# Attention pipeline rebalanced: slot depths of the gather, score and top-k rings, the order of stages on PE, ACT and Pool, and the timetable of side matmuls

A Trainium2 kernel in raw Bass, reviewed for correctness before it was run.

## The reference

~~~python
import numpy as np
import jax
import jax.numpy as jnp
def _softmax(x, axis=-1):
    return jax.nn.softmax(x, axis=axis)
def _gelu(x):
    return jax.nn.gelu(x, approximate=True)
def _silu(x):
    return jax.nn.silu(x)
def _sigmoid(x):
    return jax.nn.sigmoid(x)
def _layernorm(x, axis=-1, eps=1e-05):
    m = jnp.mean(x, axis=axis, keepdims=True)
    v = jnp.var(x, axis=axis, keepdims=True)
    return (x - m) / jnp.sqrt(v + eps)
def _scatter_add(tgt, idx, src, axis=0):
    return tgt.at[idx].add(src)
def _segment_sum(src, seg, n):
    return jax.ops.segment_sum(src, seg, n)
kernel_name = 'mk_hybrid_d1_jaxref_r8_ffb089'
def setup_inputs(seed: int=0):
    np.random.seed(seed)
    _w = jnp.asarray
    def _L0_attn_a_setup():
        import jax, jax.numpy as jnp
        import numpy as np
        DEPTH, DIM, H, DH, MKV, TOPK = (2, 128, 16, 64, 32, 64)
        INNER = H * DH
        FFD = 4 * DIM
        SCALE = DH ** (-0.5)
        EPS = 1e-05
        def layer_norm(x, g, b):
            mu = x.mean(-1, keepdims=True)
            var = ((x - mu) ** 2).mean(-1, keepdims=True)
            return (x - mu) * jax.lax.rsqrt(var + EPS) * g + b
        def attn_block(x, wq, wk, wv, mk, mv, pre, post, wo, bo):
            b, n, _ = x.shape
            q = (x @ wq).reshape(b, n, H, DH).transpose(0, 2, 1, 3)
            k = (x @ wk).reshape(b, n, H, DH).transpose(0, 2, 1, 3)
            v = (x @ wv).reshape(b, n, H, DH).transpose(0, 2, 1, 3)
            mk_b = jnp.broadcast_to(mk[None], (b, H, MKV, DH))
            mv_b = jnp.broadcast_to(mv[None], (b, H, MKV, DH))
            k = jnp.concatenate([mk_b, k], axis=2)
            v = jnp.concatenate([mv_b, v], axis=2)
            dots = jnp.einsum('bhid,bhjd->bhij', q, k) * SCALE
            dots = jnp.einsum('bhij,hk->bkij', dots, pre)
            neg = -jnp.finfo(dots.dtype).max
            j = n + MKV
            causal = jnp.arange(n)[:, None] + MKV < jnp.arange(j)[None, :]
            dots = jnp.where(causal[None, None], neg, dots)
            vk = jax.lax.top_k(dots, TOPK)[0][..., -1:]
            dots = jnp.where(dots < vk, neg, dots)
            attn = jax.nn.softmax(dots, axis=-1)
            attn = jnp.einsum('bhij,hk->bkij', attn, post)
            out = jnp.einsum('bhij,bhjd->bhid', attn, v)
            out = out.transpose(0, 2, 1, 3).reshape(b, n, INNER)
            return out @ wo + bo
        def ff_block(x, w1, b1, w2, b2):
            return jax.nn.gelu(x @ w1 + b1, approximate=False) @ w2 + b2
        key = jax.random.key(seed)
        ks = jax.random.split(key, 16)
        s = 0.02
        inp = {'x': jax.random.normal(ks[0], (4, 128, DIM), jnp.float32), 'ln1_g': jnp.ones((DEPTH, DIM), jnp.float32), 'ln1_b': jnp.zeros((DEPTH, DIM), jnp.float32), 'wq': jax.random.normal(ks[1], (DEPTH, DIM, INNER), jnp.float32) * s, 'wk': jax.random.normal(ks[2], (DEPTH, DIM, INNER), jnp.float32) * s, 'wv': jax.random.normal(ks[3], (DEPTH, DIM, INNER), jnp.float32) * s, 'mem_k': jax.random.normal(ks[4], (DEPTH, H, MKV, DH), jnp.float32), 'mem_v': jax.random.normal(ks[5], (DEPTH, H, MKV, DH), jnp.float32), 'pre_proj': jax.random.normal(ks[6], (DEPTH, H, H), jnp.float32), 'post_proj': jax.random.normal(ks[7], (DEPTH, H, H), jnp.float32), 'wo': jax.random.normal(ks[8], (DEPTH, INNER, DIM), jnp.float32) * s, 'bo': jnp.zeros((DEPTH, DIM), jnp.float32), 'ln2_g': jnp.ones((DEPTH, DIM), jnp.float32), 'ln2_b': jnp.zeros((DEPTH, DIM), jnp.float32), 'w1': jax.random.normal(ks[9], (DEPTH, DIM, FFD), jnp.float32) * s, 'b1': jnp.zeros((DEPTH, FFD), jnp.float32), 'w2': jax.random.normal(ks[10], (DEPTH, FFD, DIM), jnp.float32) * s, 'b2': jnp.zeros((DEPTH, DIM), jnp.float32)}
        return inp
    _L0_attn_a_in = _L0_attn_a_setup()
    def _L0_attn_b_setup():
        import jax, jax.numpy as jnp
        import numpy as np
        N_HEADS = 16
        def _heads(x, h):
            B, T, D = x.shape
            return x.reshape(B, T, h, D // h).transpose(0, 2, 1, 3)
        def _reference_tuple_inner(x, Wq, Wk, Wv, Wo, Wg, bg):
            h = N_HEADS
            q = _heads(x @ Wq.T, h)
            k = _heads(x @ Wk.T, h)
            v = _heads(x @ Wv.T, h)
            g = _heads(jax.nn.sigmoid(x @ Wg.T + bg), h)
            qf = jax.nn.softplus(q) * (g + 1e-06)
            kf = jax.nn.softplus(k)
            kv = kf[..., :, None] * v[..., None, :]
            kv_cum = jnp.cumsum(kv, axis=2)
            z_cum = jnp.cumsum(kf, axis=2)
            num = jnp.einsum('bhtd,bhtde->bhte', qf, kv_cum)
            den = jnp.einsum('bhtd,bhtd->bht', qf, z_cum) + 1e-06
            out = num / den[..., None]
            B, _, T, dh = out.shape
            out = out.transpose(0, 2, 1, 3).reshape(B, T, h * dh)
            out = out @ Wo.T
            return (out, kv_cum[:, :, -1], z_cum[:, :, -1])
        key = jax.random.key(seed)
        B, T, D = (1, 256, 128)
        ks = jax.random.split(key, 7)
        s = 0.02
        return {'x': jax.random.normal(ks[0], (B, T, D), jnp.float32), 'Wq': jax.random.normal(ks[1], (D, D), jnp.float32) * s, 'Wk': jax.random.normal(ks[2], (D, D), jnp.float32) * s, 'Wv': jax.random.normal(ks[3], (D, D), jnp.float32) * s, 'Wo': jax.random.normal(ks[4], (D, D), jnp.float32) * s, 'Wg': jax.random.normal(ks[5], (D, D), jnp.float32) * s, 'bg': jax.random.normal(ks[6], (D,), jnp.float32) * s}
    _L0_attn_b_in = _L0_attn_b_setup()
    def _L0_ffn_setup():
        import jax, jax.numpy as jnp
        import numpy as np
        DIM = 128
        NUM_EXPERTS = 8
        HIDDEN = 512
        CAP_FACTOR = 2.0
        B, S = (4, 256)
        key = jax.random.key(seed)
        ks = jax.random.split(key, 6)
        scale_r = 1.0 / np.sqrt(DIM)
        scale_1 = 1.0 / np.sqrt(DIM)
        scale_2 = 1.0 / np.sqrt(HIDDEN)
        return {'x': jax.random.normal(ks[0], (B, S, DIM), dtype=jnp.float32), 'router_w': jax.random.uniform(ks[1], (NUM_EXPERTS, DIM), jnp.float32, -scale_r, scale_r), 'w1': jax.random.uniform(ks[2], (NUM_EXPERTS, DIM, HIDDEN), jnp.float32, -scale_1, scale_1), 'b1': jax.random.uniform(ks[3], (NUM_EXPERTS, HIDDEN), jnp.float32, -scale_1, scale_1), 'w2': jax.random.uniform(ks[4], (NUM_EXPERTS, HIDDEN, DIM), jnp.float32, -scale_2, scale_2), 'b2': jax.random.uniform(ks[5], (NUM_EXPERTS, DIM), jnp.float32, -scale_2, scale_2)}
    _L0_ffn_in = _L0_ffn_setup()
    _d = {'L0_attn_a_x': _L0_attn_a_in['x'], 'L0_attn_a_ln1_g': _L0_attn_a_in['ln1_g'], 'L0_attn_a_ln1_b': _L0_attn_a_in['ln1_b'], 'L0_attn_a_wq': _L0_attn_a_in['wq'], 'L0_attn_a_wk': _L0_attn_a_in['wk'], 'L0_attn_a_wv': _L0_attn_a_in['wv'], 'L0_attn_a_mem_k': _L0_attn_a_in['mem_k'], 'L0_attn_a_mem_v': _L0_attn_a_in['mem_v'], 'L0_attn_a_pre_proj': _L0_attn_a_in['pre_proj'], 'L0_attn_a_post_proj': _L0_attn_a_in['post_proj'], 'L0_attn_a_wo': _L0_attn_a_in['wo'], 'L0_attn_a_bo': _L0_attn_a_in['bo'], 'L0_attn_a_ln2_g': _L0_attn_a_in['ln2_g'], 'L0_attn_a_ln2_b': _L0_attn_a_in['ln2_b'], 'L0_attn_a_w1': _L0_attn_a_in['w1'], 'L0_attn_a_b1': _L0_attn_a_in['b1'], 'L0_attn_a_w2': _L0_attn_a_in['w2'], 'L0_attn_a_b2': _L0_attn_a_in['b2'], 'L0_attn_b_Wq': _L0_attn_b_in['Wq'], 'L0_attn_b_Wk': _L0_attn_b_in['Wk'], 'L0_attn_b_Wv': _L0_attn_b_in['Wv'], 'L0_attn_b_Wo': _L0_attn_b_in['Wo'], 'L0_attn_b_Wg': _L0_attn_b_in['Wg'], 'L0_attn_b_bg': _L0_attn_b_in['bg'], 'L0_ffn_router_w': _L0_ffn_in['router_w'], 'L0_ffn_w1': _L0_ffn_in['w1'], 'L0_ffn_b1': _L0_ffn_in['b1'], 'L0_ffn_w2': _L0_ffn_in['w2'], 'L0_ffn_b2': _L0_ffn_in['b2']}
    _x0 = _d['L0_attn_a_x']
    _d['L0_attn_a_x'] = jax.random.normal(jax.random.fold_in(jax.random.key(seed), 1), (16, 256, 128), dtype=_x0.dtype)
    del _x0
    return _d
def reference(L0_attn_a_x, L0_attn_a_ln1_g, L0_attn_a_ln1_b, L0_attn_a_wq, L0_attn_a_wk, L0_attn_a_wv, L0_attn_a_mem_k, L0_attn_a_mem_v, L0_attn_a_pre_proj, L0_attn_a_post_proj, L0_attn_a_wo, L0_attn_a_bo, L0_attn_a_ln2_g, L0_attn_a_ln2_b, L0_attn_a_w1, L0_attn_a_b1, L0_attn_a_w2, L0_attn_a_b2, L0_attn_b_Wq, L0_attn_b_Wk, L0_attn_b_Wv, L0_attn_b_Wo, L0_attn_b_Wg, L0_attn_b_bg, L0_ffn_router_w, L0_ffn_w1, L0_ffn_b1, L0_ffn_w2, L0_ffn_b2):
    def _L0_attn_a_ref(x, ln1_g, ln1_b, wq, wk, wv, mem_k, mem_v, pre_proj, post_proj, wo, bo, ln2_g, ln2_b, w1, b1, w2, b2):
        import jax, jax.numpy as jnp
        import numpy as np
        DEPTH, DIM, H, DH, MKV, TOPK = (2, 128, 16, 64, 32, 64)
        INNER = H * DH
        FFD = 4 * DIM
        SCALE = DH ** (-0.5)
        EPS = 1e-05
        def layer_norm(x, g, b):
            mu = x.mean(-1, keepdims=True)
            var = ((x - mu) ** 2).mean(-1, keepdims=True)
            return (x - mu) * jax.lax.rsqrt(var + EPS) * g + b
        def attn_block(x, wq, wk, wv, mk, mv, pre, post, wo, bo):
            b, n, _ = x.shape
            q = (x @ wq).reshape(b, n, H, DH).transpose(0, 2, 1, 3)
            k = (x @ wk).reshape(b, n, H, DH).transpose(0, 2, 1, 3)
            v = (x @ wv).reshape(b, n, H, DH).transpose(0, 2, 1, 3)
            mk_b = jnp.broadcast_to(mk[None], (b, H, MKV, DH))
            mv_b = jnp.broadcast_to(mv[None], (b, H, MKV, DH))
            k = jnp.concatenate([mk_b, k], axis=2)
            v = jnp.concatenate([mv_b, v], axis=2)
            dots = jnp.einsum('bhid,bhjd->bhij', q, k) * SCALE
            dots = jnp.einsum('bhij,hk->bkij', dots, pre)
            neg = -jnp.finfo(dots.dtype).max
            j = n + MKV
            causal = jnp.arange(n)[:, None] + MKV < jnp.arange(j)[None, :]
            dots = jnp.where(causal[None, None], neg, dots)
            vk = jax.lax.top_k(dots, TOPK)[0][..., -1:]
            dots = jnp.where(dots < vk, neg, dots)
            attn = jax.nn.softmax(dots, axis=-1)
            attn = jnp.einsum('bhij,hk->bkij', attn, post)
            out = jnp.einsum('bhij,bhjd->bhid', attn, v)
            out = out.transpose(0, 2, 1, 3).reshape(b, n, INNER)
            return out @ wo + bo
        def ff_block(x, w1, b1, w2, b2):
            return jax.nn.gelu(x @ w1 + b1, approximate=False) @ w2 + b2
        for l in range(DEPTH):
            a = attn_block(layer_norm(x, ln1_g[l], ln1_b[l]), wq[l], wk[l], wv[l], mem_k[l], mem_v[l], pre_proj[l], post_proj[l], wo[l], bo[l])
            x = a + x
            f = ff_block(layer_norm(x, ln2_g[l], ln2_b[l]), w1[l], b1[l], w2[l], b2[l])
            x = f + x
        return x
    def _L0_attn_b_ref(x, Wq, Wk, Wv, Wo, Wg, bg):
        import jax, jax.numpy as jnp
        import numpy as np
        N_HEADS = 16
        def _heads(x, h):
            B, T, D = x.shape
            return x.reshape(B, T, h, D // h).transpose(0, 2, 1, 3)
        def _reference_tuple_inner(x, Wq, Wk, Wv, Wo, Wg, bg):
            h = N_HEADS
            q = _heads(x @ Wq.T, h)
            k = _heads(x @ Wk.T, h)
            v = _heads(x @ Wv.T, h)
            g = _heads(jax.nn.sigmoid(x @ Wg.T + bg), h)
            qf = jax.nn.softplus(q) * (g + 1e-06)
            kf = jax.nn.softplus(k)
            kv = kf[..., :, None] * v[..., None, :]
            kv_cum = jnp.cumsum(kv, axis=2)
            z_cum = jnp.cumsum(kf, axis=2)
            num = jnp.einsum('bhtd,bhtde->bhte', qf, kv_cum)
            den = jnp.einsum('bhtd,bhtd->bht', qf, z_cum) + 1e-06
            out = num / den[..., None]
            B, _, T, dh = out.shape
            out = out.transpose(0, 2, 1, 3).reshape(B, T, h * dh)
            out = out @ Wo.T
            return (out, kv_cum[:, :, -1], z_cum[:, :, -1])
        return _reference_tuple_inner(x, Wq, Wk, Wv, Wo, Wg, bg)[0]
    def _L0_ffn_ref(x, router_w, w1, b1, w2, b2):
        import jax, jax.numpy as jnp
        import numpy as np
        DIM = 128
        NUM_EXPERTS = 8
        HIDDEN = 512
        CAP_FACTOR = 2.0
        B, S = (4, 256)
        Bz, Sz, Dz = x.shape
        E = router_w.shape[0]
        capacity = max(1, int(Sz * CAP_FACTOR / E) + 1)
        scores = jax.nn.softmax(jnp.einsum('bsd,ed->bse', x, router_w), axis=-1)
        scores_t = jnp.swapaxes(scores, 1, 2)
        gate_vals, sel_idx = jax.lax.top_k(scores_t, capacity)
        b_idx = jnp.arange(Bz)[:, None, None]
        tokens = x[b_idx, sel_idx]
        h = jnp.einsum('becd,edh->bech', tokens, w1) + b1[None, :, None, :]
        h = jax.nn.gelu(h, approximate=False)
        y = jnp.einsum('bech,ehd->becd', h, w2) + b2[None, :, None, :]
        gated = y * gate_vals[..., None]
        out = jnp.zeros_like(x).at[b_idx, sel_idx].add(gated)
        return out
    x = L0_attn_a_x
    x = x + _L0_attn_a_ref(_layernorm(x, axis=-1), L0_attn_a_ln1_g, L0_attn_a_ln1_b, L0_attn_a_wq, L0_attn_a_wk, L0_attn_a_wv, L0_attn_a_mem_k, L0_attn_a_mem_v, L0_attn_a_pre_proj, L0_attn_a_post_proj, L0_attn_a_wo, L0_attn_a_bo, L0_attn_a_ln2_g, L0_attn_a_ln2_b, L0_attn_a_w1, L0_attn_a_b1, L0_attn_a_w2, L0_attn_a_b2)
    x = x + _L0_ffn_ref(_layernorm(x, axis=-1), L0_ffn_router_w, L0_ffn_w1, L0_ffn_b1, L0_ffn_w2, L0_ffn_b2)
    x = x + _L0_attn_b_ref(_layernorm(x, axis=-1), L0_attn_b_Wq, L0_attn_b_Wk, L0_attn_b_Wv, L0_attn_b_Wo, L0_attn_b_Wg, L0_attn_b_bg)
    x = x + _L0_ffn_ref(_layernorm(x, axis=-1), L0_ffn_router_w, L0_ffn_w1, L0_ffn_b1, L0_ffn_w2, L0_ffn_b2)
    return x
_drawn_inputs = setup_inputs
def setup_inputs(seed=0):
    import zlib
    import numpy as np
    out = dict(_drawn_inputs(seed))
    spreads = {'L0_attn_a_ln1_g': (1.0, 0.2),
     'L0_attn_a_ln1_b': (0.0, 0.1),
     'L0_attn_a_bo': (0.0, 0.1),
     'L0_attn_a_ln2_g': (1.0, 0.6),
     'L0_attn_a_ln2_b': (0.0, 0.8),
     'L0_attn_a_b1': (0.0, 0.401),
     'L0_attn_a_b2': (0.0, 0.1)}
    factors = {'L0_attn_b_Wq': 8.0,
     'L0_attn_b_Wk': 8.0,
     'L0_attn_b_Wv': 8.0,
     'L0_attn_b_Wo': 8.0,
     'L0_attn_b_Wg': 8.0,
     'L0_attn_b_bg': 64.0,
     'L0_ffn_b1': 8.0,
     'L0_ffn_b2': 6.902}
    for name, (base, spread) in spreads.items():
        noise = np.random.default_rng([zlib.crc32(name.encode()), seed]).standard_normal(out[name].shape)
        drawn = base * np.exp(spread * noise) if base else spread * noise
        out[name] = jnp.asarray(drawn.astype(out[name].dtype))
    for name, factor in factors.items():
        out[name] = (out[name] * factor).astype(out[name].dtype)
    return out
~~~

## The kernel before

This version passed the check below.

Parts that the change does not touch are left out, as marked.

~~~python
from contextlib import ExitStack
import concourse.bass as bass
from concourse import mybir
ALU = mybir.AluOpType
ACT = mybir.ActivationFunctionType
F32 = mybir.dt.float32
P = 128
B, T, D = 16, 256, 128
TT = T // P
H, DH, MKV, TOPK = 16, 64, 32, 64
DEPTH = 2
NC_H = H * DH // P
J = MKV + T
FC = 4 * D // P
ROWS = P // H
TILES = T // ROWS
HALF = TILES // TT
PAIR = 4
STEPS = 2 * PAIR
WI = [MKV + P, J]
EPS = 1e-5
MASKED = -(2.0 ** 126)
TAKEN = -3.0e38
DR, XS, ES, TS = 3, 8, 4, 3
def width(t):
    return ROWS * (t + 1) + MKV
def key_chunks(w):
    return [(j, min(P, w - j)) for j in range(0, w, P)]
class Turns:
    def __init__(self, names, banks):
        self.at = {name: n for n, name in enumerate(names)}
        self.banks = banks
    def bank(self, name):
        return self.at[name] % self.banks
    def full(self, name):
        return self.at[name] // self.banks + 1
    def free(self, name):
        return self.at[name] // self.banks
def wait(eng, sem, value):
    if value > 0:
        eng.wait_ge(sem, value)
def side_plan(av_delay):
    plan = {t: [] for t in range(TILES)}
    for n in range(4):
        plan[2 + n // 2 * 2 + av_delay].append(("av1", n))
    for h in range(H):
        plan[6 + h // 4].append(("dots1", h))
    plan[9].append(("wo1", 0))
    plan[12].append(("turn_ff", 0))
    plan[14] += [("up", 0), ("up", 1)]
    plan[16].append(("down", 0))
    for n in range(4):
        plan[18 + n // 2 * 2 + av_delay].append(("av0", n))
    plan[22].append(("wo0", 0))
    plan[22].append(("turn_qkv", 0))
    for c in range(NC_H):
        plan[24 + c // 4].append(("qk", c))
    for h in range(H):
        plan[26 + h // 8].append(("dots0", h))
    for n in range(6):
        plan[28 + n // 2].append(("v", n))
    return plan
ADD_WO1, BRING, ADD_DOWN, STATS_QKV, KMEM, ADD_WO0 = 12, 14, 18, 20, 22, 24
PLAN = side_plan(0)
ACT_PLAN = side_plan(2)
FIRST_JOBS = [("turn_qkv", 0)] + [("qk", c) for c in range(NC_H)] + [("dots0", h) for h in range(H)] \
    + [("v", n) for n in range(6)]
LAST_JOBS = [("av1", n) for n in range(4)] + [("wo1", 0), ("turn_ff", 0), ("up", 0), ("up", 1), ("down", 0)]
SIDE_BANKS = 4
def takes_bank(job):
    return not (job[0] in ("av0", "av1") and job[1] % 2)
def side_turns(jobs_of_steps):
    return Turns([(s,) + job for s, jobs in jobs_of_steps for job in jobs if takes_bank(job)], SIDE_BANKS)
def program(nc, a, out):
    with ExitStack() as ctx:
        def sb(name, shape, where=None):
            return (where or ctx).enter_context(nc.sbuf_tensor(name, shape, F32))
        def sem(name):
            return ctx.enter_context(nc.semaphore(name))
        x = sb("x", [P, B + 2, TT * D])
        ident = sb("ident", [P, P])
        minus_half = sb("minus_half", [P, TT])
        ones = sb("ones", [1, P])
# ... lines 84 to 94 left out
        banks = [ctx.enter_context(nc.psum_tensor(f"bank{i}", [P, 512], F32)) for i in range(8)]
# ... lines 96 to 103 left out
def attention(nc, a, x, ident, minus_half, ones, mv, bst, rstd, shift, vare, banks, s_load, s_set, s_diag):
    with ExitStack() as ctx:
        def sb(name, shape):
            return ctx.enter_context(nc.sbuf_tensor(name, shape, F32))
        sems = []
        def sem(name):
            s = ctx.enter_context(nc.semaphore(name))
            sems.append(s)
            return s
        wq = sb("wq", [P, DEPTH, H * DH])
# ... lines 114 to 120 left out
        bo = sb("bo", [1, DEPTH, D])
        b2 = sb("b2", [1, DEPTH, D])
        pre = sb("pre", [P, DEPTH, P])
        post = sb("post", [P, DEPTH, H * ROWS])
        own = sb("own", [P, ROWS])
        stack = sb("stack", [P, 2, DEPTH, H])
        causal = sb("causal", [P, ROWS])
        z = sb("z", [P, 2, TT * D])
        xh = sb("xh", [P, TT * D])
        xnT = sb("xnT", [P, MKV + T])
        qT = sb("qT", [P, NC_H, T])
        kmem = sb("kmem", [P, DEPTH, NC_H, MKV])
        kT = sb("kT", [P, NC_H, J])
        v = sb("v", [P, 2, 3, H * DH])
        dots = [sb(f"dots{i}", [P, H, WI[i]]) for i in range(TT)]
        gathered = sb("gathered", [P, DR, J])
        mixed = sb("mixed", [P, XS, J])
        left = sb("left", [P, 2, J])
        top = sb("top", [P, TS, TOPK])
        nmax = sb("nmax", [P, XS])
        e = sb("e", [P, ES, J])
        total = sb("total", [P, 2])
        rtotal = sb("rtotal", [P, 2])
        spost = sb("spost", [P, 2, H * ROWS])
        pT = [[sb(f"pT{i}{c}", [n, H, P]) for c, (_, n) in enumerate(key_chunks(WI[i]))] for i in range(TT)]
        oT = sb("oT", [P, NC_H, P])
        gT = sb("gT", [P, FC, T])
        mix_bank, post_bank, side_bank = banks[0:2], banks[2:4], banks[4:8]
        with nc.Block() as block:
            @block.sync
            def _(sp):
                loads = [
                    (x[:, 1:3, :].rearrange("p b (t d) -> p b t d", t=TT),
                     a["x"][0:2].rearrange("b (t p) d -> p b t d", p=P)),
                    (x[:, 3:B + 1, :].rearrange("p b (t d) -> p b t d", t=TT),
                     a["x"][2:B].rearrange("b (t p) d -> p b t d", p=P)),
                    (wq[:, :, :], a["wq"].rearrange("l p n -> p l n")),
# ... lines 158 to 164 left out
                for l in range(DEPTH):
                    loads.append((wo[:, l, :, :], a["wo"][l].rearrange("(c p) n -> p c n", p=P)))
                    loads.append((w2[:, l, :, :], a["w2"][l].rearrange("(c p) n -> p c n", p=P)))
                    loads.append((w1[:, l, :], a["w1"][l]))
                    for hh in range(2):
                        loads.append((kmem[hh * DH:(hh + 1) * DH, l, :, :],
                                      a["mem_kT"][l].rearrange("(c hh) d m -> hh d c m", hh=2)[hh]))
                for to, source in loads:
                    sp.dma_start(to, source).then_inc(s_load, 16)
                for n, name in enumerate(("pre", "post")):
                    for i in range(ROWS):
# ... lines 176 to 197 left out
            def _(dve):
# ... lines 199 to 205 left out
                for l in range(DEPTH):
                    dve.tensor_tensor(pre[:, l, :].rearrange("p (i k) -> p i k", i=ROWS),
                                      stack[:, 0, l, None, :].broadcast_to([P, ROWS, H]),
                                      own[:, :, None].broadcast_to([P, ROWS, H]), ALU.mult)
                    dve.tensor_tensor(post[:, l, :].rearrange("p (k i) -> p k i", i=ROWS),
                                      stack[:, 1, l, :, None].broadcast_to([P, H, ROWS]),
                                      own[:, None, :].broadcast_to([P, H, ROWS]), ALU.mult)
        s_gath = [sem(f"s_gath{i}") for i in range(DR)]
        s_vmem = sem("s_vmem")
        s_kmem = sem("s_kmem")
        s_mix = sem("s_mix")
        s_x = sem("s_x")
        s_masked = sem("s_masked")
        s_max = sem("s_max")
        s_dve = sem("s_dve")
        s_nmax = sem("s_nmax")
        s_e = sem("s_e")
        s_r = sem("s_r")
# ... lines 224 to 232 left out
        def run(jobs_of_steps, ln_order, tiles, x_done, x_new):
# ... lines 234 to 251 left out
            def pool_kmem(pool, s):
                if (s, "dots1", H - 1) in turns.at:
                    filled(pool, s, ("dots1", H - 1))
                pool.tensor_copy(kT[:, :, 0:MKV], kmem[:, coming[s], :, :]).then_inc(s_kmem, 1)
            def sp_vmem(sp, s):
# ... lines 257 to 269 left out
            def pe_av(pe, s, half, n, stream):
                if n % 2 == 0:
                    acquire(pe, s, (f"av{half}", n))
                b = turns.bank((s, f"av{half}", n - n % 2))
                if n == 0 and tiles:
                    wait(pe, s_p, TILES * s + (HALF if half == 0 else 0))
                if n == 0 and half == 0:
# ... lines 277 to 332 left out
            def pe_side(pe, s, name, n):
                if name == "dots1":
                    pe_dots(pe, s, 1, n)
                elif name == "dots0":
                    pe_dots(pe, s, 0, n)
                elif name == "av1":
                    pe_av(pe, s, 1, n, (s - 1) % 2)
                elif name == "av0":
                    pe_av(pe, s, 0, n, s % 2)
                elif name == "wo1":
                    pe_wo(pe, s, 1, done[s])
                elif name == "wo0":
# ... lines 345 to 357 left out
            def pe_mix(pe, n):
                w, bank = width(n % TILES), mix_bank[n % 2]
                pe.wait_ge(s_gath[n % DR], 16 * (n // DR + 1))
                wait(pe, s_x, n - 1)
                nc.tensor.matmul(bank[:, 0:w], pre[:, now[n // TILES], :], gathered[:, n % DR, 0:w],
                                 start=True, stop=True).then_inc(s_mix, 1)
            def pe_post(pe, n):
                pe.wait_ge(s_spost, n + 1)
                wait(pe, s_p, n - 1)
                for k, (j, m) in enumerate(key_chunks(width(n % TILES))):
                    last = nc.tensor.matmul(post_bank[n % 2][0:m, k * P:(k + 1) * P], e[:, n % ES, j:j + m],
                                            spost[:, n % 2, :], start=True, stop=True)
                last.then_inc(s_post, 1)
            def act_side(act, s, name, n):
                if name in ("wo0", "wo1", "down") or not takes_bank((name, n + 1)) and n % 2 == 0:
                    return
                if name in ("av0", "av1"):
                    bank, free = filled(act, s, (name, n - 1))
                    act.copy(oT[:, 2 * (n - 1):2 * (n - 1) + 4, :].rearrange("p c i -> p (c i)"), bank[:, :]) \
                       .then_inc(free, 1)
                    return
                bank, free = filled(act, s, (name, n))
                if name in ("dots0", "dots1"):
                    half = int(name[4])
                    act.copy(dots[half][:, n, :], bank[:, 0:WI[half]]).then_inc(free, 1)
# ... lines 383 to 395 left out
                elif name == "v":
                    r, m = n // 2, min(P, J - n // 2 * P)
                    act.copy(v[0:m, (s + 1) % 2, r, (n % 2) * 512:(n % 2 + 1) * 512], bank[0:m, :]).then_inc(free, 1)
            def act_copy(act, n):
                w = width(n % TILES)
                act.wait_ge(s_mix, n + 1)
                wait(act, s_r, n + 1 - XS)
                act.copy(mixed[:, n % XS, 0:w], mix_bank[n % 2][:, 0:w]).then_inc(s_x, 1)
            def act_exp(act, n):
                w = width(n % TILES)
                act.wait_ge(s_nmax, n + 1)
                if w <= TOPK:
                    wait(act, s_r, n - 1)
                    act.activation(e[:, n % ES, 0:w], mixed[:, n % XS, 0:w], ACT.Exp, bias=nmax[:, n % XS:n % XS + 1],
                                   accum_out=total[:, n % 2:n % 2 + 1]).then_inc(s_e, 1)
                else:
                    act.activation(e[:, n % ES, 0:w], mixed[:, n % XS, 0:w], ACT.Exp,
                                   bias=nmax[:, n % XS:n % XS + 1]).then_inc(s_e, 1)
            def act_probs(act, n):
                t = n % TILES
# ... lines 416 to 419 left out
                                    post_bank[n % 2][0:m, k * P:(k + 1) * P].rearrange("p (h i) -> p h i", i=ROWS))
                last.then_inc(s_p, 1)
            chain = [0]
            def link(ins):
                ins.then_inc(s_dve, 1)
                chain[0] += 1
                return chain[0]
            def dve_own(dve):
                dve.wait_ge(s_dve, chain[0])
            late = []
            def dve_inverse(dve, n):
                wait(dve, s_spost, n - 1)
                dve.reciprocal(rtotal[:, n % 2:n % 2 + 1], total[:, n % 2:n % 2 + 1]).then_inc(s_r, 1)
            def dve_top(dve, tiles_at_once):
                w = {n: width(n % TILES) for n in tiles_at_once}
                at = {}
                for n in tiles_at_once:
                    dve.wait_ge(s_masked, n + 1)
                    wait(dve, s_nmax, n + 1 - TS)
                    dve.max(top[:, n % TS, 0:8], mixed[:, n % XS, 0:w[n]]).then_inc(s_max, 1)
                while late:
                    n = late.pop(0)
                    dve.wait_ge(s_e, n + 1)
                    dve_inverse(dve, n)
                picky = [n for n in tiles_at_once if w[n] > TOPK]
                for r in range(8, TOPK, 8):
                    for n in picky:
                        if r == 8:
                            dve.wait_ge(s_max, n + 1)
                        else:
                            dve.wait_ge(s_dve, at[n])
                        source = mixed[:, n % XS, 0:w[n]] if r == 8 else left[:, n % 2, 0:w[n]]
                        at[n] = link(dve.match_replace(left[:, n % 2, 0:w[n]], top[:, n % TS, r - 8:r], source, TAKEN))
                    for n in picky:
                        dve.wait_ge(s_dve, at[n])
                        at[n] = link(dve.max(top[:, n % TS, r:r + 8], left[:, n % 2, 0:w[n]]))
                for n in picky:
                    dve.wait_ge(s_e, n + 1)
                    dve.wait_ge(s_dve, at[n])
                    at[n] = link(dve.scalar_tensor_tensor(
                        out=e[:, n % ES, 0:w[n]], in0=mixed[:, n % XS, 0:w[n]], scalar=top[:, n % TS, TOPK - 1:TOPK],
                        in1=e[:, n % ES, 0:w[n]], op0=ALU.is_ge, op1=ALU.mult, accum_out=total[:, n % 2:n % 2 + 1]))
                for n in tiles_at_once:
                    if n in picky:
                        dve.wait_ge(s_dve, at[n])
                        dve_inverse(dve, n)
                    else:
                        late.append(n)
            def dve_stats(dve, s, kind, source):
                k = norms(s, kind) - 1
                for t in range(TT):
                    link(dve.bn_stats(bst[:, t, :], source[:, t * D:(t + 1) * D]))
                dve_own(dve)
                for t in range(TT):
                    last = dve.bn_aggr(mv[:, k % 2, t, :], bst[:, t, :])
                last.then_inc(s_stats, 1)
                dve.wait_ge(s_stats, k + 1)
            def dve_wo(dve, s, half, stream):
                bank, free = filled(dve, s, (f"wo{half}", 0))
                part = z[:, stream, half * D:(half + 1) * D]
                dve.tensor_tensor(part, part, bank[:, 0:D], ALU.add).then_inc(free, 1)
            def dve_down(dve, s):
# ... lines 482 to 484 left out
                if done[s] == DEPTH - 1:
                    emptied(dve, s, ("down", 0))
                    here = x[:, bass.ds(x_done(s), 1), :]
                    link(dve.tensor_tensor(here, here, z[:, stream:stream + 1, :], ALU.add))
            pooled = [0]
            def pool_link(pool, ins):
# ... lines 491 to 493 left out
            def pool_bring(pool, s):
                if (s, "turn_ff", 0) in turns.at:
                    filled(pool, s, ("turn_ff", 0))
                pool.tensor_copy(xh[:, None, :], x[:, bass.ds(x_new(s), 1), :]).then_inc(s_xin, 1)
            def pool_norm(pool, s, kind, source, to):
                k = norms(s, kind) - 1
                m = mv[:, k % 2, :, :]
                before = {"ff": (s - 1, "turn_qkv", 0), "qkv": (s, "turn_ff", 0)}.get(kind)
                if before in turns.at:
                    filled(pool, before[0], before[1:])
                pool.wait_ge(s_stats, k + 1)
                pool_link(pool, pool.tensor_scalar(vare[:, :], m[:, :, 1], 1.0, EPS, ALU.mult, ALU.add))
                pool_link(pool, pool.tensor_tensor(rstd[:, k % 2, :], vare[:, :], minus_half[:, :], ALU.pow))
                pool_link(pool, pool.tensor_tensor(shift[:, k % 2, :], m[:, :, 0], rstd[:, k % 2, :], ALU.mult))
                for t in range(TT):
                    last = pool.tensor_scalar(to[:, t * D:(t + 1) * D], source[:, t * D:(t + 1) * D],
                                              rstd[:, k % 2, t:t + 1], shift[:, k % 2, t:t + 1], ALU.mult, ALU.subtract)
                last.then_inc(s_norm, 1)
                pool.wait_ge(s_norm, k + 1)
            def pool_nmax(pool, n):
                pool.wait_ge(s_max, n + 1)
                wait(pool, s_e, n + 1 - XS)
                pool.tensor_scalar(nmax[:, n % XS:n % XS + 1], top[:, n % TS, 0:1], -1.0, 1.0, ALU.mult, ALU.mult) \
                    .then_inc(s_nmax, 1)
            def pool_mask(pool, n):
                w = width(n % TILES)
                pool.wait_ge(s_x, n + 1)
                edge = mixed[:, n % XS, w - ROWS:w]
                pool.tensor_tensor(edge, edge, causal[:, :], ALU.add).then_inc(s_masked, 1)
            def pool_spost(pool, n):
                pool.wait_ge(s_r, n + 1)
                wait(pool, s_post, n - 1)
                pool.tensor_scalar(spost[:, n % 2, :], post[:, now[n // TILES], :], rtotal[:, n % 2:n % 2 + 1], 1.0,
                                   ALU.mult, ALU.mult).then_inc(s_spost, 1)
            with nc.Block() as block:
                @block.sync
                def _(sp):
                    if not tiles and ("v", 1) in jobs_of_steps[0][1]:
                        sp_vmem(sp, jobs_of_steps[0][0])
                    for n in range(tiles):
                        s, t = n // TILES, n % TILES
                        if t == 0:
                            emptied(sp, s - 1, ("dots0", H - 1))
                        if t == HALF:
                            emptied(sp, s, ("dots1", H - 1))
                        wait(sp, s_mix, n + 1 - DR)
                        i = ROWS * (t % HALF)
                        if t == 4 and s > 0:
                            sp_vmem(sp, s - 1)
                        sp.dma_start(gathered[:, n % DR, 0:width(t)],
                                     dots[t // HALF][i:i + ROWS, :, 0:width(t)]).then_inc(s_gath[n % DR], 16)
                    if tiles:
                        sp_vmem(sp, STEPS - 1)
                    wait(sp, s_vmem, 16 * vmems(STEPS))
                @block.tensor
                def _(pe):
                    if not tiles:
                        for s, jobs in jobs_of_steps:
                            for name, k in jobs:
                                pe_side(pe, s, name, k)
                        return
                    for n in range(4):
                        pe_mix(pe, n)
                    for n in range(0, tiles, 2):
                        if n + 4 < tiles:
                            pe_mix(pe, n + 4)
                            pe_mix(pe, n + 5)
                        if n:
                            pe_post(pe, n - 2)
                            pe_post(pe, n - 1)
                        for name, k in PLAN[n % TILES] + PLAN[n % TILES + 1]:
                            pe_side(pe, n // TILES, name, k)
                    pe_post(pe, tiles - 2)
                    pe_post(pe, tiles - 1)
                @block.scalar
                def _(act):
                    if not tiles:
                        for s, jobs in jobs_of_steps:
                            for name, k in jobs:
                                act_side(act, s, name, k)
                        return
                    for n in range(4):
                        act_copy(act, n)
                    for n in range(0, tiles, 2):
                        if n + 4 < tiles:
                            act_copy(act, n + 4)
                            act_copy(act, n + 5)
                        act_exp(act, n)
                        act_exp(act, n + 1)
                        if n:
                            act_probs(act, n - 2)
                            act_probs(act, n - 1)
                        for name, k in ACT_PLAN[n % TILES] + ACT_PLAN[n % TILES + 1]:
                            act_side(act, n // TILES, name, k)
                    act_probs(act, tiles - 2)
                    act_probs(act, tiles - 1)
                def dve_finish(dve, s, at=None):
                    if at in (None, ADD_WO1):
                        dve_wo(dve, s, 1, (s - 1) % 2)
                        emptied(dve, s, ("wo1", 0))
                        dve_stats(dve, s, "ff", z[:, (s - 1) % 2, :])
                    if at in (None, ADD_DOWN):
                        dve_down(dve, s)
                def dve_prepare(dve, s, at=None):
                    if at in (None, ADD_DOWN) and (s, "new") in ln_order:
                        dve.wait_ge(s_xin, sum(1 for r, kind in ln_order if kind == "new" and r <= s))
                        dve_stats(dve, s, "new", xh)
                    if at in (None, STATS_QKV):
                        if (s, "new") in ln_order:
                            dve.wait_ge(s_norm, norms(s, "new"))
                        dve_stats(dve, s, "qkv", z[:, (s + 1) % 2, :])
                @block.vector
                def _(dve):
                    for s, jobs in jobs_of_steps:
                        if not tiles:
                            if ("wo1", 0) in jobs:
                                dve_finish(dve, s)
                            else:
# ... lines 612 to 628 left out
                    if at in (None, STATS_QKV):
                        pool_norm(pool, s, "qkv", z[:, (s + 1) % 2, :], xh)
                    if at in (None, KMEM):
                        pool_kmem(pool, s)
                @block.gpsimd
                def _(pool):
                    if tiles:
                        for n in range(4):
                            pool_mask(pool, n)
                    for s, jobs in jobs_of_steps:
                        if not tiles:
                            if ("wo1", 0) in jobs:
                                pool_finish(pool, s)
                            else:
                                pool_prepare(pool, s)
                            continue
                        for t in range(0, TILES, 2):
                            n = TILES * s + t
                            if n + 4 < tiles:
                                pool_mask(pool, n + 4)
                                pool_mask(pool, n + 5)
                            if n:
                                pool_spost(pool, n - 2)
                                pool_spost(pool, n - 1)
                            pool_nmax(pool, n)
                            pool_nmax(pool, n + 1)
                            pool_finish(pool, s, t)
                            pool_prepare(pool, s, t)
                    if tiles:
                        pool_spost(pool, tiles - 2)
                        pool_spost(pool, tiles - 1)
            for used in sems:
                nc.sync.sem_clear(used)
            nc.all_engine_barrier(sem_only=True)
        run([(-1, FIRST_JOBS)], [(-1, "new"), (-1, "qkv")], 0, None, lambda s: 1)
        step_jobs = [job for t in range(TILES) for job in PLAN[t]]
        order = [(first + s, kind) for first in range(0, STEPS, PAIR)
                 for s, kind in ((0, "ff"), (0, "new"), (0, "qkv"), (1, "ff"), (1, "qkv"), (2, "ff"), (2, "qkv"),
                                 (3, "ff"), (3, "new"), (3, "qkv"))]
        with nc.Fori(0, B * PAIR // (2 * STEPS)) as turn:
            def slot(s):
                return turn * (2 * STEPS // PAIR) + (2 * (s // PAIR) + {0: 0, 3: 1}[s % PAIR])
            run([(s, step_jobs) for s in range(STEPS)], order, TILES * STEPS, slot, lambda s: slot(s) + 2)
        run([(STEPS, LAST_JOBS)], [(STEPS, "ff")], 0, lambda s: B, None)
EXPERTS, HIDDEN = 8, 512
CAPACITY = int(T * 2.0 / EXPERTS) + 1
HC = HIDDEN // P
GROUP = 8
LH, LD = 16, D // 16
LGROUP = 8
ROWG = 4
PAD = ROWG * LD + LD
LEPS = 1e-6
class Tail:
    def __init__(self, nc, ctx, x, ident, minus_half, mv, bst, rstd, vare):
        self.nc, self.x, self.ident, self.minus_half = nc, x, ident, minus_half
        self.mv, self.bst, self.rstd, self.vare = mv, bst, rstd, vare
        self.xh = ctx.enter_context(nc.sbuf_tensor("xh2", [P, 2, TT * D], F32))
        self.xnT = ctx.enter_context(nc.sbuf_tensor("xnT2", [P, 2, T], F32))
        names = ("s_agg", "s_stat", "s_vare", "s_rstd", "s_tok", "s_turned", "s_xnT")
        self.sems = [ctx.enter_context(nc.semaphore(name)) for name in names]
# ... lines 690 to 701 left out
    def pool_rstd(self, pool, i):
        pool.wait_ge(self.stat, i + 1)
        pool.tensor_scalar(self.vare[:, :], self.mv[:, i % 2, :, 1], 1.0, EPS, ALU.mult, ALU.add) \
            .then_inc(self.var, 1)
        pool.wait_ge(self.var, i + 1)
# ... lines 707 to 710 left out
    def dve_norm(self, dve, i, slot):
# ... lines 712 to 714 left out
        for t in range(TT):
            last = dve.tensor_scalar(self.xh[:, i % 2, t * D:(t + 1) * D],
                                     self.x[:, bass.ds(slot, 1), t * D:(t + 1) * D].rearrange("p o d -> p (o d)"),
                                     self.mv[:, i % 2, t, 0:1], self.rstd[:, i % 2, t:t + 1],
                                     ALU.subtract, ALU.mult)
        last.then_inc(self.tok, 1)
    def pe_turn(self, pe, i, bank):
# ... lines 722 to 735 left out
class Experts:
    def __init__(self, nc, a, ctx):
        def sb(name, shape):
            return ctx.enter_context(nc.sbuf_tensor(name, shape, F32))
# ... lines 740 to 745 left out
        for n in range(EXPERTS):
            self.loads.append((self.w1[:, n, :], a["ew1"][n]))
            self.loads.append((self.w2[:, n, :, :], a["ew2"][n].rearrange("(c p) n -> p c n", p=P)))
        self.xall = sb("xall", [P, B, T])
        self.score = sb("score", [P, TT, B, EXPERTS])
        self.one = sb("one_each", [P, TT, B])
        self.inv = sb("inv_each", [P, TT, B])
        self.turned = sb("sturn", [P, T])
        self.left = sb("sleft", [P, T])
        self.top = sb("stop", [P, -(-CAPACITY // 8) * 8])
        self.above = sb("above", [P, T])
        self.equal = sb("equal", [P, T])
# ... lines 758 to 769 left out
        self.sem = {name: ctx.enter_context(nc.semaphore("e" + name)) for name in names}
# ... lines 771 to 815 left out
    def choose(self, nc, f, banks):
# ... lines 817 to 821 left out
        with nc.Block() as block:
            @block.vector
            def _(dve):
                count = [0]
                def link(ins):
                    ins.then_inc(s["s_link"], 1)
                    count[0] += 1
                    dve.wait_ge(s["s_link"], count[0])
                link(dve.memset(self.unit[:, :], 1.0))
                link(dve.tensor_reduce(one, score, mybir.AxisListType.X, ALU.max))
                dve.tensor_tensor(score, score, one[:, :, None].broadcast_to(flat), ALU.subtract) \
                   .then_inc(s["s_unit"], 1)
                dve.wait_ge(s["s_exp"], 1)
                link(dve.tensor_reduce(one, score, mybir.AxisListType.X, ALU.add))
                link(dve.reciprocal(inv, one))
                dve.tensor_tensor(score, score, inv[:, :, None].broadcast_to(flat), ALU.mult) \
                   .then_inc(s["s_unit"], 1)
                dve.wait_ge(s["s_act"], 1)
                source = self.turned[:, :]
                for r in range(0, CAPACITY, 8):
                    link(dve.max(self.top[:, r:r + 8], source))
                    if r + 8 < CAPACITY:
                        link(dve.match_replace(self.left[:, :], self.top[:, r:r + 8], source, TAKEN))
                        source = self.left[:, :]
                last = self.top[:, CAPACITY - 1:CAPACITY]
                link(dve.tensor_scalar(self.above[:, :], self.turned[:, :], last, None, ALU.is_gt, ALU.add,
                                       accum_out=self.count[:, :]))
                link(dve.tensor_scalar(self.equal[:, :], self.turned[:, :], last, None, ALU.is_equal))
                link(dve.tensor_scalar(self.room[:, :], self.count[:, :], -1.0, float(CAPACITY), ALU.mult, ALU.add))
                link(dve.tensor_tensor_scan(self.run_of[:, :], self.unit[:, :], self.equal[:, :], 0.0,
                                            ALU.mult, ALU.add))
                link(dve.scalar_tensor_tensor(out=self.equal[:, :], in0=self.run_of[:, :], scalar=self.room[:, :],
                                              in1=self.equal[:, :], op0=ALU.is_le, op1=ALU.mult))
                link(dve.tensor_tensor(self.above[:, :], self.above[:, :], self.equal[:, :], ALU.add))
                dve.tensor_tensor(self.turned[:, :], self.turned[:, :], self.above[:, :], ALU.mult) \
                   .then_inc(s["s_unit"], 1)
            @block.scalar
# ... lines 859 to 879 left out
    def mix(self, nc, f, banks):
# ... lines 881 to 883 left out
        with nc.Fori(0, B // GROUP) as group:
# ... lines 885 to 920 left out
            with nc.Block() as block:
# ... lines 922 to 965 left out
                def _(dve):
                    prepare(dve, "gates", 0)
                    prepare(dve, "start", 0)
                    for k in range(last_k + 1):
# ... lines 970 to 975 left out
                        for t in range(TT):
# ... lines 977 to 980 left out
                            last = dve.scalar_tensor_tensor(out=to, in0=down_bank[k % 2][:, t * D:(t + 1) * D],
                                                            scalar=self.g[:, i % 2, t, n:n + 1], in1=part,
                                                            op0=ALU.mult, op1=ALU.add)
                        last.then_inc(s["s_acc"], 1)
                        if i + 1 < GROUP and n == 6:
# ... lines 986 to 991 left out
class Linear:
    def __init__(self, nc, a, ctx):
        def sb(name, shape):
            return ctx.enter_context(nc.sbuf_tensor(name, shape, F32))
        self.wT = sb("lwT", [P, 5, D])
        self.nbg = sb("nbg", [P, 1])
        self.loads = [(self.wT[:, n, :], a[name]) for n, name in enumerate(("lq", "lk", "lg", "lv", "lo"))]
        self.loads.append((self.nbg[:, :], a["lbg"]))
        self.head = sb("lhead", [P, LH])
        self.fourth = sb("lfourth", [P, ROWG])
# ... lines 1002 to 1017 left out
        self.sem = {name: ctx.enter_context(nc.semaphore("l" + name)) for name in names}
# ... lines 1019 to 1021 left out
    def run(self, nc, f, banks):
# ... lines 1023 to 1026 left out
        with nc.Fori(0, B // LGROUP) as group:
            with nc.Block() as block:
# ... lines 1029 to 1138 left out
                def pool_heads(pool, i):
                    pool.wait_ge(s["s_qf"], i + 1)
                    wait(pool, s["s_sc"], per * (i - 1))
                    for m in range(ROWG):
                        last = pool.tensor_scalar(self.qx[:, i % 2, m, :], self.qf[:, i % 3, :],
                                                  self.fourth[:, m:m + 1], 1.0, ALU.mult, ALU.mult)
                    last.then_inc(s["s_qx"], 1)
                @block.gpsimd
# ... lines 1147 to 1159 left out
                def dve_features(dve, i):
                    dve.wait_ge(s["s_mag"], 3 * i + 3)
                    wait(dve, s["s_sc"], per * (i - 1))
                    dve.scalar_tensor_tensor(out=self.soft[:, i % 2, :], in0=qk_bank[:, :], scalar=0.0,
                                             in1=self.mag[:, i % 2, :], op0=ALU.max, op1=ALU.add) \
                       .then_inc(s["s_soft"], 1)
                    dve.wait_ge(s["s_eg"], i + 1)
# ... lines 1167 to 1171 left out
                    dve.scalar_tensor_tensor(out=self.qf[:, i % 3, :], in0=sig, scalar=LEPS,
                                             in1=self.soft[:, i % 2, 0:T], op0=ALU.add, op1=ALU.mult) \
                       .then_inc(s["s_qf"], 1)
                def dve_scores(dve, i):
                    wait(dve, s["s_o"], i - 1)
                    for t in range(TT):
                        for r in range(rows):
                            q = i * per + t * rows + r
                            dve.wait_ge(s["s_sc"], q + 1)
                            dve.tensor_tensor(self.s[:, i % 2, t, r, :, :],
                                              s_bank[q % len(s_bank)][:, :].rearrange("p (m t) -> p m t", m=ROWG),
                                              self.tri[:, None, :].broadcast_to([P, ROWG, P]), ALU.mult) \
                               .then_inc(s["s_s"], 1)
                    dve.wait_ge(s["s_st"], i + 1)
# ... lines 1186 to 1228 left out
def tail(nc, a, x, ident, minus_half, mv, bst, rstd, vare, banks, s_tail, s_mask):
    with ExitStack() as ctx:
# ... lines 1231 to 1234 left out
        with nc.Block() as block:
            @block.sync
            def _(sp):
                for to, source in loads:
                    sp.dma_start(to, source).then_inc(s_tail, 16)
                sp.wait_ge(s_tail, 16 * len(loads))
            @block.gpsimd
# ... lines 1242 to 1268 left out
def kernel(**inputs):
# ... lines 1270 to 1291 left out
    for name, value in laid.items():
        arrays[f"in_{name}"] = value
        args[name] = nc.dram_tensor(f"in_{name}", value.shape, _mybir.dt.from_np(value.dtype), kind="ExternalInput").ap()
    out = nc.dram_tensor("out", (B, T, D), _mybir.dt.float32, kind="ExternalOutput").ap()
# ... lines 1296 to 1298 left out
~~~

## The change

The change shifts SBUF from the score ring to the gather ring (`DR` 3 to 4, `XS` 8 to 6) and gives `top` as many slots as `mixed`, so the top-k stage no longer waits on a three-slot ring. On PE, ACT and Pool, the work that finishes older tiles now comes before the work that fetches tile n+4. The second-half `av1` matmuls are spread over four pairs of tiles, and `dots1` and `wo1` move two tiles later, to even out the load on TensorE.

~~~diff
--- before.py
+++ after.py
@@ -20,9 +20,9 @@
 WI = [MKV + P, J]
 EPS = 1e-5
 MASKED = -(2.0 ** 126)
 TAKEN = -3.0e38
-DR, XS, ES, TS = 3, 8, 4, 3
+DR, XS, ES = 4, 6, 4
 def width(t):
     return ROWS * (t + 1) + MKV
 def key_chunks(w):
     return [(j, min(P, w - j)) for j in range(0, w, P)]
@@ -38,20 +38,20 @@
         return self.at[name] // self.banks
 def wait(eng, sem, value):
     if value > 0:
         eng.wait_ge(sem, value)
-def side_plan(av_delay):
+def side_plan(av1_at, av0_at):
     plan = {t: [] for t in range(TILES)}
     for n in range(4):
-        plan[2 + n // 2 * 2 + av_delay].append(("av1", n))
+        plan[av1_at[n]].append(("av1", n))
     for h in range(H):
-        plan[6 + h // 4].append(("dots1", h))
-    plan[9].append(("wo1", 0))
+        plan[8 + h // 4].append(("dots1", h))
+    plan[11].append(("wo1", 0))
     plan[12].append(("turn_ff", 0))
     plan[14] += [("up", 0), ("up", 1)]
     plan[16].append(("down", 0))
     for n in range(4):
-        plan[18 + n // 2 * 2 + av_delay].append(("av0", n))
+        plan[av0_at[n]].append(("av0", n))
     plan[22].append(("wo0", 0))
     plan[22].append(("turn_qkv", 0))
     for c in range(NC_H):
         plan[24 + c // 4].append(("qk", c))
@@ -60,10 +60,10 @@
     for n in range(6):
         plan[28 + n // 2].append(("v", n))
     return plan
 ADD_WO1, BRING, ADD_DOWN, STATS_QKV, KMEM, ADD_WO0 = 12, 14, 18, 20, 22, 24
-PLAN = side_plan(0)
-ACT_PLAN = side_plan(2)
+PLAN = side_plan((2, 4, 6, 8), (18, 18, 20, 20))
+ACT_PLAN = side_plan((6, 6, 8, 8), (20, 20, 22, 22))
 FIRST_JOBS = [("turn_qkv", 0)] + [("qk", c) for c in range(NC_H)] + [("dots0", h) for h in range(H)] \
     + [("v", n) for n in range(6)]
 LAST_JOBS = [("av1", n) for n in range(4)] + [("wo1", 0), ("turn_ff", 0), ("up", 0), ("up", 1), ("down", 0)]
 SIDE_BANKS = 4
@@ -135,9 +135,9 @@
         dots = [sb(f"dots{i}", [P, H, WI[i]]) for i in range(TT)]
         gathered = sb("gathered", [P, DR, J])
         mixed = sb("mixed", [P, XS, J])
         left = sb("left", [P, 2, J])
-        top = sb("top", [P, TS, TOPK])
+        top = sb("top", [P, XS, TOPK])
         nmax = sb("nmax", [P, XS])
         e = sb("e", [P, ES, J])
         total = sb("total", [P, 2])
         rtotal = sb("rtotal", [P, 2])
@@ -434,10 +434,10 @@
                 w = {n: width(n % TILES) for n in tiles_at_once}
                 at = {}
                 for n in tiles_at_once:
                     dve.wait_ge(s_masked, n + 1)
-                    wait(dve, s_nmax, n + 1 - TS)
-                    dve.max(top[:, n % TS, 0:8], mixed[:, n % XS, 0:w[n]]).then_inc(s_max, 1)
+                    wait(dve, s_nmax, n + 1 - XS)
+                    dve.max(top[:, n % XS, 0:8], mixed[:, n % XS, 0:w[n]]).then_inc(s_max, 1)
                 while late:
                     n = late.pop(0)
                     dve.wait_ge(s_e, n + 1)
                     dve_inverse(dve, n)
@@ -448,17 +448,17 @@
                             dve.wait_ge(s_max, n + 1)
                         else:
                             dve.wait_ge(s_dve, at[n])
                         source = mixed[:, n % XS, 0:w[n]] if r == 8 else left[:, n % 2, 0:w[n]]
-                        at[n] = link(dve.match_replace(left[:, n % 2, 0:w[n]], top[:, n % TS, r - 8:r], source, TAKEN))
+                        at[n] = link(dve.match_replace(left[:, n % 2, 0:w[n]], top[:, n % XS, r - 8:r], source, TAKEN))
                     for n in picky:
                         dve.wait_ge(s_dve, at[n])
-                        at[n] = link(dve.max(top[:, n % TS, r:r + 8], left[:, n % 2, 0:w[n]]))
+                        at[n] = link(dve.max(top[:, n % XS, r:r + 8], left[:, n % 2, 0:w[n]]))
                 for n in picky:
                     dve.wait_ge(s_e, n + 1)
                     dve.wait_ge(s_dve, at[n])
                     at[n] = link(dve.scalar_tensor_tensor(
-                        out=e[:, n % ES, 0:w[n]], in0=mixed[:, n % XS, 0:w[n]], scalar=top[:, n % TS, TOPK - 1:TOPK],
+                        out=e[:, n % ES, 0:w[n]], in0=mixed[:, n % XS, 0:w[n]], scalar=top[:, n % XS, TOPK - 1:TOPK],
                         in1=e[:, n % ES, 0:w[n]], op0=ALU.is_ge, op1=ALU.mult, accum_out=total[:, n % 2:n % 2 + 1]))
                 for n in tiles_at_once:
                     if n in picky:
                         dve.wait_ge(s_dve, at[n])
@@ -512,9 +512,9 @@
                 pool.wait_ge(s_norm, k + 1)
             def pool_nmax(pool, n):
                 pool.wait_ge(s_max, n + 1)
                 wait(pool, s_e, n + 1 - XS)
-                pool.tensor_scalar(nmax[:, n % XS:n % XS + 1], top[:, n % TS, 0:1], -1.0, 1.0, ALU.mult, ALU.mult) \
+                pool.tensor_scalar(nmax[:, n % XS:n % XS + 1], top[:, n % XS, 0:1], -1.0, 1.0, ALU.mult, ALU.mult) \
                     .then_inc(s_nmax, 1)
             def pool_mask(pool, n):
                 w = width(n % TILES)
                 pool.wait_ge(s_x, n + 1)
@@ -554,14 +554,14 @@
                         return
                     for n in range(4):
                         pe_mix(pe, n)
                     for n in range(0, tiles, 2):
+                        if n:
+                            pe_post(pe, n - 2)
+                            pe_post(pe, n - 1)
                         if n + 4 < tiles:
                             pe_mix(pe, n + 4)
                             pe_mix(pe, n + 5)
-                        if n:
-                            pe_post(pe, n - 2)
-                            pe_post(pe, n - 1)
                         for name, k in PLAN[n % TILES] + PLAN[n % TILES + 1]:
                             pe_side(pe, n // TILES, name, k)
                     pe_post(pe, tiles - 2)
                     pe_post(pe, tiles - 1)
@@ -574,16 +574,16 @@
                         return
                     for n in range(4):
                         act_copy(act, n)
                     for n in range(0, tiles, 2):
-                        if n + 4 < tiles:
-                            act_copy(act, n + 4)
-                            act_copy(act, n + 5)
                         act_exp(act, n)
                         act_exp(act, n + 1)
                         if n:
                             act_probs(act, n - 2)
                             act_probs(act, n - 1)
+                        if n + 4 < tiles:
+                            act_copy(act, n + 4)
+                            act_copy(act, n + 5)
                         for name, k in ACT_PLAN[n % TILES] + ACT_PLAN[n % TILES + 1]:
                             act_side(act, n // TILES, name, k)
                     act_probs(act, tiles - 2)
                     act_probs(act, tiles - 1)
@@ -643,16 +643,16 @@
                                 pool_prepare(pool, s)
                             continue
                         for t in range(0, TILES, 2):
                             n = TILES * s + t
-                            if n + 4 < tiles:
-                                pool_mask(pool, n + 4)
-                                pool_mask(pool, n + 5)
                             if n:
                                 pool_spost(pool, n - 2)
                                 pool_spost(pool, n - 1)
                             pool_nmax(pool, n)
                             pool_nmax(pool, n + 1)
+                            if n + 4 < tiles:
+                                pool_mask(pool, n + 4)
+                                pool_mask(pool, n + 5)
                             pool_finish(pool, s, t)
                             pool_prepare(pool, s, t)
                     if tiles:
                         pool_spost(pool, tiles - 2)
~~~

## The check

The check is the build for the chip, then a run in the instruction-level simulator with its race detector on. The run must end, and the outputs must be finite and agree with the reference within bounds. The ways it can end:

A. it passes
B. a data race: two accesses to the same memory (SBUF, PSUM or DRAM) that nothing orders, a PSUM bank conflict among them
C. a semaphore race: a wait that different increments can meet, or an increment or clear that is not ordered with a wait and can change what the wait sees
D. deadlock or hang: instructions wait on each other for ever, whether the build finds the cycle, the simulator stops, or the run times out
E. NaN or inf turns up in an output or on the way
F. wrong values: finite, but they differ from the reference by more than the check allows
G. a read of memory that was never written or still holds another tile's data, or an access out of bounds
H. the build refuses the kernel: no space, an operand or instruction that the hardware rules do not allow, or a check of the builder such as low-precision accumulation
I. the chip stops the program with an error

## The review, before the run

**Score ring, `mixed`, now 6 slots (least trusted).** ACT writes it in `act_copy`, Pool edits the edge, and DVE and `act_exp` read it. Reuse is guarded by `wait(act, s_r, n + 1 - XS)`. In iteration n, `act_copy(n + 5)` needs `s_r >= n`, so tile n-1 must be inverted.
- ACT has just run `act_probs(n - 1)`, whose post product needs `pool_spost(n - 1)`, which waits `s_r >= n`. The tighter ring therefore adds no new wait.
- For the late tiles (t = 0..3, widths 40 to 64), the inverse runs inside `dve_top(n, n+1)` after two maxes. Those need masks up to n+1, made in Pool iteration n-4. At the start, tiles 0..3 are preloaded, and 4 and 5 are copied in iteration 0 after `act_exp(0)` and `act_exp(1)`, which need only masks 0 and 1.
- `s_r` for a tile follows `s_e` and, for picky tiles, the awaited `scalar_tensor_tensor`. All readers are done before reuse.

**`top`, 6 slots.** Pool's read is covered by `wait(dve, s_nmax, n + 1 - XS)`. DVE's own reads are covered by the waits on `at[n]` before the inverse. Every visible `TS` index became `XS`.

**`nmax`.** `wait(pool, s_e, n + 1 - XS)` uses the same modulus as the slot. Safe.

**`gathered`, 4 slots.** The DMA waits `s_mix >= n + 1 - DR`. PE waits `16 * (n // DR + 1)` on one semaphore per slot, and the next DMA on that slot follows the mix that consumed the previous one. No partial counts mix.

**`e`, 4 slots.** `act_exp(n)` follows `act_probs(n - 4)` of the previous ACT iteration, which waited for the post matmul reading that slot. The reorder keeps this. `total`, `rtotal` and `spost` keep their two-slot waits.

**Cycle through the reordered engines.**
- Pool iteration n: spost(n-1) needs the inverse of n-1; nmax(n+1) needs max(n+1), masked two iterations earlier; mask(n+4) needs copy(n+4).
- ACT iteration n: exp(n), probs(n-1), copy(n+4), sides.
- PE iteration n: post(n-1), mix(n+4), sides. Mix n+5 needs `s_x >= n + 4`, which is copy(n+3) from ACT iteration n-2.
- Pool's mask now precedes `pool_finish`. At t=12 it needs copy(16), which ACT reaches before waiting for `turn_ff`, and PE issues mix(16) before `turn_ff`. The order is acyclic.

**Side timetable.** PE runs `av1` at 2, 4, 6, 8 and ACT empties at 6 and 8.
- In `PLAN[8]` and `ACT_PLAN[8]`, `av1` is appended before `dots1`, so both engines keep bank order.
- Counting from `av1` 0 as job 0, `dots1` 2 is job 4 and reuses its bank, freed in ACT iteration 6. `dots1` 3 is job 5 and reuses the bank of `av1` 2, freed first thing in ACT's sides at 8, after PE's `av1` 3.
- `wo1` on PE in iteration 10 follows the ACT copies to `oT` in 6 and 8; DVE takes it at `ADD_WO1` = 12.
- `dots1` 15 is copied in ACT iteration 10; the gather of tile 16 waits `emptied(sp, s, ("dots1", H - 1))`, and `pe_mix(16)` runs in iteration 12.
- `pool_kmem` at 22 waits explicitly for `dots1` 15.
- `av0` times are unchanged.

**Longer lives.** `pT[1]` is read until t=8 and next written by `act_probs(16)` in iteration 18, after ACT waited on both `av1` banks. `v[(s-1) % 2]` is next written by the `v` jobs at t=28; the memory load at t=4 belongs to the other slot, as far as its hidden body can be inferred.

**PSUM.** Mix banks wait `s_x >= n - 1` and post banks `s_p >= n - 1`. The Trainium skill's PSUM page requires two engines to be kept apart per bank and quadrant, and these waits do so. Splitting an `av` pair over iterations leaves its bank's instruction sequence unchanged.

**Space and trips.** Per partition: +1152 B `gathered`, -2304 B `mixed`, +768 B `top`, -8 B `nmax`, a net saving. One semaphore is added. 256 tiles is not a multiple of 6, but each trip clears its semaphores behind a barrier, so slots restart at 0 safely.

**Numerics.** The arithmetic on each tile is unchanged.

The remaining doubt is in the omitted bodies (`sp_vmem`, the rest of `pe_av`, the DVE main loop).

Chances: A 90%, B 3%, C 1%, D 3%, E 0.5%, F 1%, G 0.5%, H 0.8%, I 0.2%.

Forecast: A

## The result

The version passed the check.

## Why

The pass is explained by the couplings below. Each is read from the printed code as far as it goes, since no run with a part left out is shown. "Iteration n" is the pass of the pair loop `for n in range(0, tiles, 2)` with that n.

**Order of stages on ACT and Pool.** ACT now does `act_exp(act, n)` before `act_copy(act, n + 4)`. Pool now does `pool_nmax(pool, n)` before `pool_mask(pool, n + 4)`.
- ACT's move needs Pool's. Suppose Pool had kept its old order.
- In Pool's code, `pool_mask(4)` would then stand before `pool_nmax(0)`. In ACT's code, `act_exp(0)` stands before `act_copy(4)`.
- Pool would wait in the mask for `s_x` to reach 5, which `act_copy(4)` gives. ACT would wait in `act_exp(0)` for `s_nmax` to reach 1, which `pool_nmax(0)` gives. Both would stop for ever (not run).
- With both moved, `pool_nmax(n)` needs the max of tile n, whose mask was made in Pool iteration n-4 or in the four preloaded masks. No cycle forms.

**Six slots of `mixed`.** `wait(act, s_r, n + 1 - XS)` makes `act_copy(n + 5)` wait for `s_r >= n`.
- `act_probs(n - 1)`, now earlier in the same ACT iteration, already depends on that value through `pool_spost`, which waits `s_r`.
- `s_r` comes after the last readers of the slot. `dve_inverse` follows `dve.wait_ge(s_dve, at[n])` for picky tiles. For the others it follows `dve.wait_ge(s_e, n + 1)` and the earlier max.
- The old ACT order with five slots would have hung. `act_copy(n + 5)` would have waited for the inverse of tile n, and that needs `act_exp(n)`, later in ACT's code (not run).

**`top` and `nmax`.** `wait(dve, s_nmax, n + 1 - XS)` uses the same depth as the slot index `n % XS`. All printed uses of `TS` were replaced. The change also drops `TS` from the line that set it, so a use left behind would have failed on an undefined name when the kernel was built. A slot index still taken modulo 3 would have named a different slot from `n % XS` wherever `n % XS` is 3 or more (not run).

**Side timetable.** The order of jobs within PE and within ACT is the same as before, so bank turns keep their sequence. What changes is where the jobs sit against the main stream. The tight place is `plan[8 + h // 4].append(("dots1", h))`.
- `dots1` 15 falls at tile 11, so PE issues it in iteration 10. `pe_mix(16)` comes in iteration 12, ahead of that iteration's side jobs.
- SP gathers tile 16 only after `emptied(sp, s, ("dots1", H - 1))`.
- One tile later, `dots1` 15 would fall into the side jobs of iteration 12, behind `pe_mix(16)` on PE. PE would wait for the gather, SP for ACT's copy, and ACT for a matmul PE had not reached (not run).

**Gather ring.** Each of the four slots has its own `s_gath[n % DR]`, and a slot is reused only after `wait(sp, s_mix, n + 1 - DR)`.

**Restart of each trip.** A trip has 32 × 8 = 256 tiles, and 256 leaves remainder 4 over 6. The rings restart at slot 0 after `nc.sync.sem_clear(used)` and the barrier.

The evidence does not settle the bodies left out, among them `sp_vmem`, part of `pe_av`, the start of `act_probs`, the helpers `filled`, `emptied` and `acquire`, and the DVE main loop. The pass says that no fault showed there, not which line prevents one. It says nothing about speed.

## On a chip

A simulator pass leaves the chip's numerics and real engine timing open. The Trainium skill's ScalarE page on activation LUTs gives a measured error of up to 165 ULP for `Exp`, and nothing shown says how closely the simulator follows that table. No chip run is shown.

## The review in hindsight

The forecast was right. The deciding step was listing each engine's iteration in its new order and tying the entries together: "mask(n+4) needs copy(n+4)" against "exp(n), probs(n-1), copy(n+4), sides". The count that the six-slot wait asks for nothing `act_probs(n - 1)` had not already required also closed the place rated least trustworthy.

There are small flaws. "Pool's mask now precedes `pool_finish`" presents as new something that was true before. The real move is that the mask now follows `pool_spost` and `pool_nmax`, and the review did not say that ACT's reorder depends on it.

The review noted that `dots1` 15 is copied in iteration 10 and that `pe_mix(16)` runs in iteration 12. It did not say that this uses all the room the timetable has.

Its argument for `e` takes it that `act_probs` waits for the post matmul. That wait must lie in lines left out, so the printed code could not confirm it.

## What to carry to other kernels

When a ring's depth changes, check that the slot index and the reuse wait carry the same depth at every use, and that the awaited counter comes after the last reader that no other wait covers; in this version they match and the check passed. When stages are reordered on several engines at once, write out each engine's new order for one iteration and follow every wait to its producer, because the moves may be safe only together. For DMA rings, keep one semaphore per slot in flight, as `s_gath` does; the Trainium skill's DMA page reports stale reads when two DMAs in flight shared one.
